# A change to a kernel

A Trainium2 kernel in raw Bass. Each change is traced through the code before it is run; then its result is given, and at the end why.

## The inputs

From the reference program:

~~~python
kernel_name = 'mk_gnn_resnorm_d2_gnn_r8_248d2e'
~~~

The reference program's inputs, by name, type and shape:

~~~text
x: float32 [6250, 256]
src: int32 [200000]
dst: int32 [200000]
edge_type_6: int32 [200000]
edge_type_64: int32 [200000]
L0_gnn_query_emb: float32 [256]
L0_gnn_Wq: float32 [256, 256]
L0_gnn_bq: float32 [256]
L0_gnn_Wk: float32 [256, 256]
L0_gnn_bk: float32 [256]
L0_gnn_Wv: float32 [256, 256]
L0_gnn_bv: float32 [256]
L0_gnn_rel_w: float32 [64, 64]
L0_gnn_Wo: float32 [256, 256]
L0_gnn_bo: float32 [256]
L0_gnn_gamma: float32 [256]
L0_gnn_beta: float32 [256]
L1_gnn_W: float32 [6, 256, 256]
L1_gnn_b: float32 [6, 256]
L1_gnn_in_proj_w: float32 [768, 256]
L1_gnn_in_proj_b: float32 [768]
L1_gnn_attn_out_w: float32 [256, 256]
L1_gnn_attn_out_b: float32 [256]
L1_gnn_proj_w: float32 [256, 256]
L1_gnn_proj_b: float32 [256]
~~~

## The kernel

This version passes the check below. Parts that the changes do not touch are left out, as marked.

~~~python
from contextlib import ExitStack
import concourse.bass as bass
from concourse import mybir
ALU = mybir.AluOpType
ACT = mybir.ActivationFunctionType
AXX = mybir.AxisListType.X
F32 = mybir.dt.float32
BF16 = mybir.dt.bfloat16
I32 = mybir.dt.int32
U16 = mybir.dt.uint16
P = 128
N = 6250
E = 200000
D = 256
H = 4
HD = D // H
R6 = 6
# ... lines 18 to 23 stand in the diff
NB = -(-N // P)
# ... lines 25 to 33 stand in the diff
SBW = 12
UN = 250
NU = N // UN
NW = NU * SBW
# ... lines 38 to 44 left out
G0, G1 = -(-K0 // P), -(-(K1 + 24) // P)
# ... lines 46 to 53 left out
    def sb(self, name, shape, dt=F32):
        return self.ctx.enter_context(self.nc.sbuf_tensor(f"{self.tag}_{name}", shape, dt))
    def ps(self, name, shape, dt=F32):
        return self.ctx.enter_context(self.nc.psum_tensor(f"{self.tag}_{name}", shape, dt))
    def sem(self, name):
        if not self.give_back:
            return self.ctx.enter_context(self.nc.semaphore(f"{self.tag}_{name}"))
        self.sems.append(self.nc.alloc_semaphore(f"{self.tag}_{name}"))
        return self.sems[-1]
# ... lines 63 to 65 left out
class Count:
    def __init__(self, sem):
        self.sem, self.n = sem, 0
    def up(self, ins):
        self.n += 1
        ins.then_inc(self.sem, 1)
        return self.n
def past(i, n):
    return not isinstance(i, int) or i >= n
# ... lines 75 to 81 stand in the diff
        ends = s.sb("ends", [P, NW], U16)
        before = s.sb("before", [P, NW], I32)
        slot = s.sb("slot", [P, NW], I32)
        ubase = s.sb("ubase", [1, NU, 2], I32)
# ... lines 86 to 89 left out
        whole = s.sb("whole", [P, NU])
# ... lines 91 to 95 left out
        of_unit = s.sb("of_unit", [NU, 3, SBW])
# ... lines 97 to 103 stand in the diff
        junk = s.sb("junk", [P, 512])
        pcol_i = s.sb("pcol_i", [P, 1], I32)
# ... lines 106 to 113 left out
        diag = [s.sb(f"diag{i}", [P, 4, P]) for i in range(2)]
        srow = s.sb("srow", [P, GB1 * P])
# ... lines 116 to 124 left out
        rng = [s.sb(f"rng{L}", [P, G1]) for L in range(2)]
# ... lines 126 to 144 stand in the diff
        kv = [s.sb(f"kv{i}", [P, KV]) for i in range(2)]
        qs = [s.sb(f"qs{i}", [P, 4, 2, 2, WQ]) for i in range(2)]
        rt = [s.sb(f"rt{i}", [R64, 4, P]) for i in range(2)]
        p_b = s.ps("pb", [P, 512])
        p_rows = s.ps("prows", [P, 512])
        p_t = s.ps("pt", [P, 512])
# ... lines 151 to 157 stand in the diff
        pe = Count(s.sem("pe_done"))
        gathered = [s.sem(f"gathered{i}") for i in range(GB0 + GB1)]
        rows_in = [s.sem(f"rows_in{i}") for i in range(G0)]
        rows0_out = s.sem("rows0_out")
        tables_out = s.sem("tables_out")
        w_in = s.sem("w_in")
        x_zero = s.sem("x_zero")
        x_in = [s.sem(f"x_in{i}") for i in range(2)]
# ... lines 166 to 170 left out
        kv_done = s.sem("kv_done")
# ... lines 172 to 174 left out
        out_q = [s.sem(f"out_q{i}") for i in range(2)]
# ... lines 176 to 182 stand in the diff
        NR = (NQ, NW)
# ... lines 184 to 186 left out
        def each(eng, body):
            body(0, 0, True, P)
            body(1, 1, True, P)
            with eng.Fori(1, NB // 2 - 1) as k:
                body(k * 2, 0, False, P)
                body(k * 2 + 1, 1, False, P)
            body(NB - 3, 0, False, P)
            body(NB - 2, 1, False, P)
            body(NB - 1, 0, False, N - (NB - 1) * P)
# ... lines 196 to 198 left out
        with nc.Block() as block:
            @block.vector
            def _(eng):
                v = nc.vector
                def link(ins):
                    eng.wait_ge(dve.sem, dve.up(ins))
                    return dve.n
# ... lines 206 to 228 left out
                def starts(L):
                    for g in range(GB[L]):
                        at = L * GB0 + g
                        eng.wait_ge(gathered[at], 16)
                        link(v.tensor_copy(found[:, :], found_i[:, at, :]))
                        link(v.tensor_scalar(junk[:, :], found[:, :], bounds[:, L, g:g + 1], 0.0,
                                             ALU.is_lt, ALU.add, accum_out=cnt2[:, L, g:g + 1]))
                    link(v.scalar_tensor_tensor(start[:, L, 0:GB[L]], crow[:, L, 0:GB[L]], 512.0, cnt2[:, L, 0:GB[L]],
                                                ALU.mult, ALU.add))
                    plan["starts", L] = diagonals(L, start[:, L, :], 0, GB[L])
                def tile_counts(L):
                    nr, cs = NR[L], CS[L]
                    product()
                    link(v.tensor_copy(srow[:, 0:P * GB[L]], p_b[:, 0:P * GB[L]]))
                    link(v.tensor_tensor(tiles[:, 0:nr], srow[:, 1:nr + 1], srow[:, 0:nr], ALU.subtract))
                    link(v.tensor_scalar(num_i[:, 0:nr], tiles[:, 0:nr], float(cs - 1), None, ALU.add))
                    link(v.tensor_scalar(shr_i[:, 0:nr], num_i[:, 0:nr], cs.bit_length() - 1, None,
                                         ALU.logical_shift_right))
# ... lines 247 to 329 left out
                def layer1_lists():
# ... lines 331 to 338 left out
                    plan["lists1"] = link(v.tensor_tensor(keep[:, 1:G1 * P], rngrow[:, 1:G1 * P],
# ... lines 340 to 349 stand in the diff
                        link(v.scalar_tensor_tensor(rf[:, 0, :], rf[:, 0, :], float(R6), rf[:, 2, :],
                                                    ALU.mult, ALU.add))
# ... lines 352 to 359 stand in the diff
                        link(v.tensor_copy(dst[:, P * g:P * g + P], p_rows[:, P * k:P * k + P]))
                    plan["taken", L, g] = dve.n
                def all_rows(L):
                    for g in range(GK[L]):
                        make_rows(L, g)
# ... lines 365 to 372 stand in the diff
                plan["ident"] = link(v.tensor_scalar(t.ident[:, :], t.iota[:, 0:P], t.col[:, 0:1], None, ALU.is_equal))
# ... lines 374 to 380 left out
                link(v.tensor_copy(heads[:, :], p_b[:, 0:HEADS]))
# ... lines 382 to 391 stand in the diff
                ranges(0)
# ... lines 393 to 401 left out
            def _(eng):
                eng.iota(pcol_i[:, :], [[0, 1]], base=0, channel_multiplier=1).then_inc(iota_done, 2)
# ... lines 404 to 427 stand in the diff
                        if g >= G0:
# ... lines 429 to 445 stand in the diff
                            eng.wait_ge(dve.sem, plan["starts", L])
                            summed(L, GB[L])
                    if SPREAD <= n < SPREAD + 3:
                        eng.wait_ge(dve.sem, plan["spread", n - SPREAD])
                        pe.up(eng.matmul(p_b[:, 0:NW], t.ones[0:NU, :], spread[:, :, :].rearrange("p u x -> p (u x)"),
                                         start=True, stop=True))
                    for L in range(2):
# ... lines 453 to 459 left out
                        if 0 <= at < GK[L]:
                            eng.wait_ge(dve.sem, plan["rows", L, at])
# ... lines 462 to 468 stand in the diff
                                     start=True, stop=True))
                def turn(i):
                    par = i % 2
                    eng.wait_ge(x_in[par], (i // 2) * 16 + 16)
# ... lines 473 to 477 left out
                def tile(i):
# ... lines 479 to 485 left out
                    for k in range(2):
                        for c in range(2):
                            mm = eng.matmul(p_q[:, P * k:P * k + P], w[:, c, 2 * D + P * k:2 * D + P * k + P],
# ... lines 489 to 495 stand in the diff
                    mm.then_inc(kv_ps, 1)
                    of_tables(2 * i + 1)
# ... lines 498 to 503 stand in the diff
                            rel[:, :], qs[par][:, :, k, :, :], start=True, stop=True)
                    mm.then_inc(r_ps, 1)
                assert ROWS[1] + G1 <= 2 * NB
# ... lines 507 to 513 stand in the diff
            @block.scalar
# ... lines 515 to 529 stand in the diff
# ... lines 530 to 533 left out
                def tile(i, par, first, rows):
# ... lines 535 to 538 left out
                    for k in range(2):
                        for e in range(2):
                            rows_ = slice(HD * e, HD * e + HD)
                            act(qs[par][rows_, :, k, e, :],
                                p_q[rows_, P * k:P * k + P].rearrange("p (w n) -> p w n", w=4),
                                ACT.Identity, bias=bq8[rows_, k:k + 1], scale=0.125).then_inc(q_done, 1)
                    if another(i):
                        enhance(i + 1, 1 - par)
# ... lines 547 to 558 stand in the diff
                    act(rt[par][:, :, :].rearrange("p w c -> p (w c)"), p_r[par][0:R64, :],
                        ACT.Copy).then_inc(rt_done, 1)
# ... lines 561 to 567 stand in the diff
                    eng.wait_ge(out_r[par], 16 * ((NB + 1 - par) // 2))
            @block.sync
# ... lines 570 to 583 stand in the diff
                    if rows < P:
                        eng.wait_ge(x_zero, 1)
                    eng.dma_start(x[par][0:rows, :], a["x"][bass.ds(i * P, rows), :]).then_inc(x_in[par], 16)
# ... lines 587 to 611 stand in the diff
                eng.wait_ge(rows0_out, 32)
                eng.wait_ge(tables_out, 16 * 7)
def attend_phase(nc, a, t):
    with ExitStack() as ctx:
        s = Scope(nc, ctx, "at", give_back=True)
        CH = 4
        GN = K0 // CH
        U = 8
# ... lines 620 to 626 stand in the diff
        row = [s.sb(f"row{i}", [P, 2 * CH * C0], BF16) for i in range(4)]
# ... lines 628 to 641 left out
        p_k = [s.ps(f"p_k{i}", [P, 512]) for i in range(2)]
# ... lines 643 to 649 left out
        row_in = [s.sem(f"row_in{i}") for i in range(4)]
# ... lines 651 to 667 left out
        cleared = s.sem("cleared")
        setup = s.sem("setup")
# ... lines 670 to 681 left out
        with nc.Block() as block:
            @block.gpsimd
            def _(eng):
                def gather(u, j, m):
# ... lines 686 to 690 left out
                    if past(u, U):
                        eng.wait_ge(o_ps, (u - U) * 2 + 2)
                        eng.sem_inc(t.pool_on, 1)
# ... lines 694 to 700 stand in the diff
            @block.sync
            def _(eng):
                eng.dma_start(bk[:, :], a["L0_gnn_bk"].rearrange("(k p) -> p k", p=P),
                              allow_slow_non_contiguous=True).then_inc(bk_in, 16)
                eng.sem_inc(stored, 1)
                def load(w, b, free):
                    if past(w, 4):
                        eng.wait_ge(rec_in, w * 8)
                    if free is not None:
                        eng.wait_ge(s_ps, free)
                    eng.dma_start(rec[:, b:b + 4, 0:P], t.q0[bass.ds(w * P, 4 * P), :].rearrange("(w p) c -> p w c", p=P)
                                  ).then_inc(rec_in, 16)
                    eng.dma_start(rec[0:R64, b:b + 4, P:2 * P],
                                  t.r0[bass.ds(w * R64, 4 * R64), :].rearrange("(w p) c -> p w c", p=R64)
                                  ).then_inc(rec_in, 16)
# ... lines 716 to 721 left out
                def values(of, w, n, top_value, low=0):
                    return nc.values_load_multi_w_load_instructions(
                        of[0:1, bass.ds(w, n)], engines=[mybir.EngineType.SP], min_val=low, max_val=top_value,
                        skip_runtime_bounds_check_because=why)[1]
# ... lines 726 to 734 left out
                def update_constants():
# ... lines 736 to 742 left out
                    eng.dma_start(t.bv[:, :], a["L0_gnn_bv"].rearrange("(k p) -> p k", p=P),
                                  allow_slow_non_contiguous=True).then_inc(t.uw_in, 16)
                    eng.dma_start(t.br[:, :], a["L1_gnn_b"].rearrange("r o -> (r o)").partition_broadcast(P)
# ... lines 746 to 755 stand in the diff
# ... lines 756 to 768 left out
            def _(eng):
                def turn_keys(u, j):
                    eng.wait_ge(kv_in[j], (u - j) * 8 + 64)
                    for k, taken in enumerate((kt_low, kt_high)):
# ... lines 773 to 779 stand in the diff
# ... lines 780 to 797 left out
                def weigh(u, j):
                    eng.wait_ge(pt_done, u + 1)
                    for b in range(2):
                        if past(u, 1):
                            eng.wait_ge(acc_done, u * CH - CH + 2 * b + 2)
                        for c in range(2 * b, 2 * b + 2):
# ... lines 804 to 810 stand in the diff
                        turn_shares(u - BEHIND, (j - BEHIND) % U)
                    if exists(u + 1) and exists(u) and not (isinstance(u, int) and u + 1 == GN):
                        turn_keys(u + 1, (j + 1) % U)
                    if exists(u):
# ... lines 815 to 821 stand in the diff
            def _(eng):
                act = nc.scalar.activation
                def load_rows(n, b):
# ... lines 825 to 832 stand in the diff
# ... lines 833 to 886 left out
            def _(eng):
                v = nc.vector
                def set_rows(m, part):
                    v.tensor_copy(idx[:, 4 * CH * part:4 * CH * part + 4 * CH], t.src0[:, bass.ds(m * 2 * CH, 4 * CH)]
                                  ).then_inc(idx_set, 1)
# ... lines 892 to 935 left out
                def group(u, j, m):
# ... lines 937 to 949 left out
# ... lines 950 to 955 stand in the diff
                eng.wait_ge(setup, 2)
                v.tensor_scalar(mask[:, :], t.iota[:, 0:WQ], col64[:, 0:1], -BIG, ALU.not_equal, ALU.mult
                                ).then_inc(setup, 1)
# ... lines 959 to 962 left out
                ins.then_inc(cleared, 1)
                v.memset(acc[:, ACCS - 1, :], 0.0).then_inc(cleared, 1)
# ... lines 965 to 973 stand in the diff
                run(eng, group)
def update_phase(nc, a, t):
# ... lines 976 to 988 stand in the diff
        rden = s.sb("rden", [P, H])
        own = s.sb("own", [P, D])
        mean = s.sb("mean", [P, D])
# ... lines 992 to 1009 left out
        p_r = [s.ps(f"pr{i}", [P, 512]) for i in range(3)]
        w_in, x_in = t.uw_in, t.ux_in
# ... lines 1012 to 1014 left out
        row_step = s.sem("row_step")
# ... lines 1016 to 1026 left out
        def each(eng, body):
            for j in range(3 * R):
                body(j, j % R, j // R, P)
            with eng.Fori(3, NB // R) as k:
                for j in range(R):
                    body(k * R + j, j, k, P)
            body(NB - 1, 0, NB // R, N - (NB - 1) * P)
        assert NB % R == 1
        with nc.Block() as block:
            @block.sync
            def _(eng):
# ... lines 1038 to 1046 left out
                def tile(i, b, k, rows):
# ... lines 1048 to 1052 left out
                    if rows < P:
# ... lines 1054 to 1070 stand in the diff
                each(eng, tile)
# ... lines 1072 to 1079 left out
            def _(eng):
                tt = nc.gpsimd.tensor_tensor
                def affine(i, b):
# ... lines 1083 to 1092 left out
                        eng.wait_ge(x1_done, (i - R) * 2 + 2)
# ... lines 1094 to 1100 stand in the diff
                    if past(i, 1):
                        affine(i - 1, (b - 1) % R)
                eng.wait_ge(w_in, 16 * 8)
# ... lines 1104 to 1155 left out
            def _(eng):
# ... lines 1157 to 1186 left out
                copy_rows(NB - 1, (NB - 1) % R)
# ... lines 1188 to 1199 stand in the diff
                    v.tensor_tensor(den[:, :].rearrange("p (k e) -> p k e", k=2), mass,
                                    none[:, :].rearrange("p (k e) -> p k e", k=2), ALU.add).then_inc(row_step, 1)
                    yield
                    eng.wait_ge(row_step, i * 5 + 2)
                    v.reciprocal(rden[:, :], den[:, :]).then_inc(row_step, 1)
# ... lines 1205 to 1213 stand in the diff
                    if past(i, 1):
                        eng.wait_ge(turned, i)
                    v.tensor_tensor(msg[:, :], mean[:, :], own[:, :], ALU.add).then_inc(msg_done, 1)
# ... lines 1217 to 1296 left out
def relate_mix_phase(nc, a, out, t):
    with ExitStack() as ctx:
        s = Scope(nc, ctx, "rm")
        SN = SBW * WN
        SR = SBW * WR
        QP = 4 * WR
        HH = SN // 2
# ... lines 1304 to 1306 left out
        BANKS, XR, OR, AR, IR = 3, 25, 15, 25, 75
        src = s.sb("src", [P, G1 * P], I32)
        row = s.sb("row", [P, G1 * P])
        keep = s.sb("keep", [P, G1 * P])
        need = s.sb("need", [1, G1 * P // 5], U16)
        ends = s.sb("ends", [1, NW], U16)
        slot = s.sb("slot", [1, NW], I32)
        ubase = s.sb("ubase", [1, 2 * NU], I32)
# ... lines 1315 to 1342 left out
        rden = [s.sb(f"rden{i}", [WR, H]) for i in range(4)]
        gd = [s.sb(f"gd{i}", [WR, H, WN]) for i in range(4)]
        gt = [s.sb(f"gt{i}", [WR, GT]) for i in range(2)]
        srow = s.sb("srow", [WR, SBW, D])
# ... lines 1347 to 1365 left out
        x_in = [s.sem(f"x_in{i}") for i in range(XR // 5)]
        hot = s.sem("hot")
        summed = s.sem("summed")
# ... lines 1369 to 1371 left out
        w_in = s.sem("w_in")
# ... lines 1373 to 1410 left out
        def each(eng, turn):
            for r in range(LEAD):
                turn(0, r, None, r - (LEAD - SBW))
            frame(turn, 0)
            with eng.Fori(1, NU - 2) as i:
                frame(turn, i)
            frame(turn, NU - 2)
            frame(turn, NU - 1)
# ... lines 1419 to 1776 left out
                def set_rows(k, n):
                    v_.tensor_copy(idx[:, 25 * n % IR:25 * n % IR + 25], src[:, bass.ds(k * CHUNKS + n * 25, 25)]
                                   ).then_inc(idx_set, 1)
                    if past(k * 3 + n, 3):
                        eng.wait_ge(hot, k * 15 + n * 5 - 10)
                    v_.tensor_copy(rw[:, 25 * n % IR:25 * n % IR + 25], row[:, bass.ds(k * CHUNKS + n * 25, 25)]
                                   ).then_inc(rw_set, 1)
# ... lines 1784 to 1920 left out
def resnorm_gnn(nc, a, out):
# ... lines 1922 to 1929 stand in the diff
        t.q0 = nc.dram_tensor("q0", [NQ * P, P], F32, kind="Internal").ap()
        t.r0 = nc.dram_tensor("r0", [NQ * R64, P], F32, kind="Internal").ap()
        t.tables1 = [nc.dram_tensor(f"tables1_{k}", [P if k < 3 else 1, width], dt, kind="Internal").ap()
                     for k, (dt, width) in enumerate(((I32, G1 * P), (F32, G1 * P), (F32, G1 * P), (U16, G1 * P),
                                                      (U16, NW), (I32, NW), (I32, 2 * NU)))]
# ... lines 1935 to 1940 left out
        t.ident = s.sb("ident", [P, P])
        t.ident_b = s.sb("ident_b", [P, P], BF16)
        t.ones = s.sb("ones", [P, P])
# ... lines 1944 to 1949 left out
            t.fresh0 = s0.sb("fresh0", [P, 2 * G0 * P])
# ... lines 1951 to 1988 left out
~~~

## The check

Each version is built for the chip and then run in the instruction-level simulator with its race detector on. The run must end, and the outputs must be finite and agree with the reference within bounds. A version can fail by a data race, a semaphore race, a deadlock, NaN or inf, wrong values, a read of memory that it has not written, or a refusal by the build. The simulator fills memory that was never written with NaN and refuses most reads of bytes that still belong to an earlier tile. The race detector takes semaphore waits and drains, with what follows from them, as order. Queue order serves between TensorE's matmuls and transposes, except in the row-tile case below; on another engine it does not order a compute instruction's write after an earlier compute instruction's read, whatever the distance. It also counts as data races, when nothing orders them, two engines on one PSUM bank and 32-partition quadrant, reads included; two matmuls from different row tiles of one tiling mode into one bank and quadrant; and two Pool instructions in which different Q7 cores both read or both write the same 16 partitions, the cores being counted from each operand's start partition. A wait on an engine's compute instruction covers its earlier compute instructions. Most reads of SBUF or PSUM bytes last written under another tensor's name are refused, padding included.

## Change 1, to the kernel above

~~~diff
--- before.py
+++ after.py
@@ -18,6 +18,9 @@
 R64 = 64
 EPAD = 392 * 512
 HEADS = -(-E // 512)
+PADS = 64
+PADW = (EPAD - E) // PADS
+assert PADS * PADW == EPAD - E
 FAR = 1 << 20
 BIG = float(2 ** 100)
 EPS = 1e-5
@@ -25,9 +28,14 @@
 C0 = 128
 WQ = 32
 NQ = NB * P // WQ
+EP = 125
+EW = E // EP
+assert EP * EW == E
 K0 = -(-(E // C0 + NQ + 1) // 8) * 8
 VP = 2 * HD + 1
-KV = D + 2 * VP
+KV = 2 * D
+KVW = KV + 32
+VAT, KAT = (15, 400), 144
 RING = 16
 WN = 21
 WR = WN * R6
@@ -75,7 +83,10 @@
 def prepare_phase(nc, a, t):
     with ExitStack() as ctx:
         s = Scope(nc, ctx, "pre", give_back=True)
-        src1 = s.sb("src1", [P, G1 * P], I32)
+        shared = s.sb("shared", [P, EW * 4], I32)
+        src1 = shared[:, 0:G1 * P]
+        win_i = shared[0:1, G1 * P:G1 * P + G0 * P]
+        rload_i = shared[0:1, G1 * P + G0 * P:G1 * P + 2 * G0 * P]
         row1 = s.sb("row1", [P, G1 * P])
         keep = s.sb("keep", [P, G1 * P])
         need = s.sb("need", [P, G1 * P], U16)
@@ -97,7 +108,8 @@
         spread = s.sb("spread", [NU, NU, SBW])
         sorted_start = s.sb("sorted_start", [P, NW])
         base = s.sb("base", [P, NW + 1])
-        pad_i = s.sb("pad_i", [2, EPAD - E], I32)
+        pad_d = s.sb("pad_d", [PADS, PADW], I32)
+        pad_e = s.sb("pad_e", [PADS, PADW, 4], I32)
         heads_i = s.sb("heads_i", [1, HEADS], I32)
         heads_r = s.sb("heads_r", [1, HEADS])
         heads = s.sb("heads", [P, HEADS])
@@ -126,19 +138,19 @@
         e0f = s.sb("e0f", [P, G1])
         e0i = [s.sb(f"e0i{L}", [P, G1], I32) for L in range(2)]
         rngneg = [s.sb(f"rngneg{L}", [P, G1]) for L in range(2)]
-        rows_i = s.sb("rows_i", [P, G0, 3, P], I32)
+        rows_i = s.sb("rows_i", [P, G0, P, 4], I32)
+        plain = rows_i[:, :, :, :].rearrange("p g e k -> p (g e k)")[0:EP, 0:4 * EW].rearrange("p (k e) -> p k e", k=4)
+        joined = shared[0:EP, :].rearrange("p (e k) -> p e k", k=4)
         rows_f = [s.sb(f"rows_f{i}", [P, 3, P]) for i in range(2)]
         rows_b = s.sb("rows_b", [P, G0, 2, C0], BF16)
         rngrow = s.sb("rngrow", [P, G1 * P + 1])
-        win = s.sb("win", [1, G0 * P])
-        win_i = s.sb("win_i", [1, G0 * P], I32)
-        rload_i = s.sb("rload_i", [1, G0 * P], I32)
+        win = row1[0:1, 0:G0 * P]
         w = s.sb("w", [P, 2, 3 * D])
         bqcol = s.sb("bqcol", [P, 2])
         bq8 = s.sb("bq8", [P, 2])
         qcol = s.sb("qcol", [P, 2])
         qcol01 = s.sb("qcol01", [P, 2])
-        relc = s.sb("relc", [P, R64])
+        relr = s.sb("relr", [R64, 2, HD])
         rel = s.sb("rel", [P, R64])
         x = [s.sb(f"x{i}", [P, D]) for i in range(2)]
         enh = [s.sb(f"enh{i}", [P, 2, P]) for i in range(2)]
@@ -151,7 +163,12 @@
         p_q = s.ps("pq", [P, 512])
         p_kv = [s.ps(f"pkv{i}", [P, 512]) for i in range(2)]
         p_r = [s.ps(f"pr{i}", [P, 512]) for i in range(2)]
-        arrays_padded = s.sem("arrays_padded")
+        dst_padded = s.sem("dst_padded")
+        arrays_in = s.sem("arrays_in")
+        joined_done = s.sem("joined_done")
+        edges_out = s.sem("edges_out")
+        rel_ps = s.sem("rel_ps")
+        rel_done = s.sem("rel_done")
         heads_in = s.sem("heads_in")
         iota_done = s.sem("iota_done")
         dve = Count(s.sem("dve_done"))
@@ -176,7 +193,7 @@
         out_r = [s.sem(f"out_r{i}") for i in range(2)]
         setup = s.sem("setup")
         W_LOADS = 6 + 1 + 1 + 2
-        names = ("src", "dst", "edge_type_6", "edge_type_64")
+        names = ("edge_type_64", "src", "dst", "edge_type_6")
         plan = {}
         GK = (G0, G1)
         GB = (GB0, GB1)
@@ -340,10 +357,11 @@
                                                           rngrow[:, 0:G1 * P - 1], ALU.is_equal))
                 def make_rows(L, g):
                     rf = rows_f[g % 2]
-                    eng.wait_ge(rows_in[g % G0], 48 * (1 + L + g // G0))
-                    link(v.tensor_copy(rf[:, :, :], rows_i[:, g % G0, :, :]))
+                    eng.wait_ge(rows_in[g % G0], 16 * (1 + L + g // G0))
+                    link(v.tensor_copy(rf[:, :, :].rearrange("p k e -> p e k"), rows_i[:, g % G0, :, L:L + 3]))
                     plan["read", L, g] = dve.n
-                    link(v.tensor_scalar(rf[:, 1, :], rf[:, 1, :], rngneg[L][:, g:g + 1], None, ALU.add))
+                    dst = rf[:, 2 - L, :]
+                    link(v.tensor_scalar(dst, dst, rngneg[L][:, g:g + 1], None, ALU.add))
                     if L == 1:
                         link(v.scalar_tensor_tensor(rf[:, 1, :], rf[:, 1, :], float(R6), rf[:, 2, :],
                                                     ALU.mult, ALU.add))
@@ -352,8 +370,8 @@
                         plan["rows", L, g] = dve.n
                     else:
                         plan["rows", L, g] = dve.n
-                        link(v.tensor_scalar(rf[:, 1, :], rf[:, 1, :], float(WQ), None, ALU.min))
-                        plan["rows_b"] = link(v.tensor_copy(rows_b[:, g, :, :], rf[:, 1:3, :]))
+                        link(v.tensor_scalar(dst, dst, float(WQ), None, ALU.min))
+                        plan["rows_b"] = link(v.tensor_copy(rows_b[:, g, :, :], rf[:, 0:3:2, :]))
                 def take_rows(L, g):
                     product()
                     for dst, k in ((t.src0, 0),) if L == 0 else ((src1, 0), (row1, 1)):
@@ -365,8 +383,9 @@
                         if g:
                             take_rows(L, g - 1)
                     take_rows(L, GK[L] - 1)
-                link(v.memset(pad_i[:, :], 0))
-                plan["pad0"] = link(v.memset(pad_i[0:1, :], FAR))
+                plan["pad_d"] = link(v.memset(pad_d[:, :], FAR))
+                link(v.memset(pad_e[:, :, :], 0))
+                plan["pad_e"] = link(v.memset(pad_e[:, :, 2:3], FAR))
                 eng.wait_ge(iota_done, 4)
                 link(v.tensor_copy(t.col[:, :], pcol_i[:, :]))
                 link(v.tensor_copy(t.iota[:, :], t.iota_i[:, :]))
@@ -382,10 +401,11 @@
                 look_up(0)
                 look_up(1)
                 starts(0)
+                starts(1)
                 tile_counts(0)
                 first_edges(0)
-                starts(1)
                 tile_counts(1)
+                eng.wait_ge(edges_out, 32)
                 sort_units()
                 first_edges(1)
                 row_bases(0)
@@ -404,24 +424,26 @@
                 eng.iota(t.iota_i[:, :], [[1, IW]], base=0, channel_multiplier=0).then_inc(iota_done, 2)
                 for par in range(2):
                     eng.memset(qs[par][:, :, :, :, :], 0.0).then_inc(setup, 1)
-                    eng.memset(kv[par][:, :], 1.0).then_inc(setup, 1)
                 eng.wait_ge(w_in, 16 * W_LOADS)
                 tsc = nc.gpsimd.tensor_scalar
                 tsc(qcol01[:, :], qcol[:, :], 0.1, None, ALU.mult).then_inc(setup, 1)
                 tsc(bq8[:, :], bqcol[:, :], 0.125, None, ALU.mult).then_inc(setup, 1)
-                tsc(rel[:, :], relc[:, :], 0.2, None, ALU.mult).then_inc(setup, 1)
-                eng.memset(t.fresh0[:, :], 0.0).then_inc(iota_done, 1)
-                eng.wait_ge(iota_done, 5)
-                eng.memset(t.fresh0[:, 0:1], -2.0 * BIG).then_inc(iota_done, 1)
-                eng.wait_ge(arrays_padded, 16 * 8)
+                eng.wait_ge(dst_padded, 32)
                 for L in range(2):
                     eng.wait_ge(dve.sem, plan["crow", L])
                     for g in range(GB[L]):
                         eng.indirect_dma_start(
                             out=found_i[:, L * GB0 + g, :], out_offset=None,
-                            in_=t.pads["dst"].rearrange("(r c) -> r c", c=512),
+                            in_=t.pad_dst.rearrange("(r c) -> r c", c=512),
                             in_offset=bass.IndirectOffsetOnAxis(ap=crow_i[:, L, g:g + 1], axis=0),
                         ).then_inc(gathered[L * GB0 + g], 16)
+                for k in range(4):
+                    eng.wait_ge(arrays_in, 16 * 4)
+                    eng.tensor_copy(joined[:, :, k], plain[:, k, :]).then_inc(joined_done, 1)
+                eng.memset(t.fresh0[:, :], 0.0).then_inc(iota_done, 1)
+                eng.wait_ge(iota_done, 5)
+                eng.memset(t.fresh0[:, 0:1], -2.0 * BIG).then_inc(iota_done, 1)
+                eng.wait_ge(edges_out, 32)
                 for L in range(2):
                     eng.wait_ge(dve.sem, plan["e0", L])
                     for g in range(GK[L]):
@@ -429,17 +451,15 @@
                             eng.wait_ge(dve.sem, plan["read", 1, g - G0])
                         elif L:
                             eng.wait_ge(dve.sem, plan["read", 0, g])
-                        for k, name in enumerate(("src", "dst", ("edge_type_64", "edge_type_6")[L])):
-                            eng.indirect_dma_start(
-                                out=rows_i[:, g % G0, k, :], out_offset=None,
-                                in_=t.pads[name].rearrange("(r c) -> r c", c=1),
-                                in_offset=bass.IndirectOffsetOnAxis(ap=e0i[L][:, g:g + 1], axis=0),
-                            ).then_inc(rows_in[g % G0], 16)
+                        eng.indirect_dma_start(
+                            out=rows_i[:, g % G0, :, :].rearrange("p e k -> p (e k)"), out_offset=None,
+                            in_=t.edges, in_offset=bass.IndirectOffsetOnAxis(ap=e0i[L][:, g:g + 1], axis=0),
+                        ).then_inc(rows_in[g % G0], 16)
                 eng.wait_ge(x_turned, NB - 2)
                 eng.memset(x[0][:, :], 0.0).then_inc(x_zero, 1)
             @block.tensor
             def _(eng):
-                STARTS, SPREAD, RANGES, ROWS = (6, 18), 22, (36, 63), (46, 72)
+                STARTS, SPREAD, RANGES, ROWS = (9, 10), 23, (36, 66), (47, 75)
                 def of_tables(n):
                     for L in range(2):
                         if n == STARTS[L]:
@@ -462,7 +482,7 @@
                             if at:
                                 eng.wait_ge(dve.sem, plan["taken", L, at - 1])
                             for k in range(1 + L):
-                                mm = eng.transpose(p_rows[:, P * k:P * k + P], rows_f[at % 2][:, k, :], t.ident[:, :])
+                                mm = eng.transpose(p_rows[:, P * k:P * k + P], rows_f[at % 2][:, 1 - L + k, :], t.ident[:, :])
                             pe.up(mm)
                 def summed(d, many):
                     pe.up(eng.matmul(p_b[:, 0:P * many], t.ones[:, :], diag[d][:, 0:many, :].rearrange("p g c -> p (g c)"),
@@ -489,7 +509,7 @@
                                             enh[par][:, c, :], start=(c == 0), stop=(c == 1))
                     mm.then_inc(q_ps, 1)
                     if i >= 2:
-                        eng.wait_ge(kv_done, i * 3 - 3)
+                        eng.wait_ge(kv_done, i - 1)
                     for k in range(2):
                         mm = eng.matmul(p_kv[par][:, :], enh[par][:, k, :], w[:, k, 0:2 * D],
                                         start=(k == 0), stop=(k == 1))
@@ -498,6 +518,8 @@
                     eng.wait_ge(q_done, i * 4 + 4)
                     if i >= 2:
                         eng.wait_ge(rt_done, i - 1)
+                    else:
+                        eng.wait_ge(rel_done, 1)
                     for k in range(2):
                         mm = eng.matmul(
                             p_r[par][0:R64, :].rearrange("p (w h n) -> p w h n", w=4, h=H)[:, :, 2 * k:2 * k + 2, :],
@@ -507,7 +529,9 @@
                 eng.wait_ge(dve.sem, plan["heads_r"])
                 pe.up(eng.matmul(p_b[:, 0:HEADS], t.ones[0:1, :], heads_r[:, :], start=True, stop=True))
                 eng.wait_ge(w_in, 16 * W_LOADS)
-                eng.wait_ge(setup, 7)
+                eng.transpose(p_r[0][:, 0:R64], relr[:, :, :].rearrange("t e d -> t (e d)"), t.ident[0:R64, 0:R64]
+                              ).then_inc(rel_ps, 1)
+                eng.wait_ge(setup, 4)
                 turn(0)
                 for i in range(NB):
                     tile(i)
@@ -515,15 +539,17 @@
             def _(eng):
                 act = nc.scalar.activation
                 for k in range(2):
-                    for j, name in enumerate(("L0_gnn_Wk", "L0_gnn_Wv", "L0_gnn_Wq")):
-                        eng.dma_start(w[:, k, D * j:D * j + D], a[name][P * k:P * k + P, :]).then_inc(w_in, 16)
+                    rows = slice(P * k, P * k + P)
+                    eng.dma_start(w[:, k, 2 * D:3 * D], a["L0_gnn_Wq"][rows, :]).then_inc(w_in, 16)
+                    eng.dma_start(w[:, k, P:P + D], a["L0_gnn_Wk"][rows, :]).then_inc(w_in, 16)
+                    eng.dma_start(w[:, k, 0:2 * D].rearrange("p (b c) -> p b c", c=P)[:, 0:4:3, :],
+                                  a["L0_gnn_Wv"][rows, :].rearrange("p (b c) -> p b c", c=P)).then_inc(w_in, 16)
                 eng.dma_start(bqcol[:, :], a["L0_gnn_bq"].rearrange("(k p) -> p k", p=P),
                               allow_slow_non_contiguous=True).then_inc(w_in, 16)
                 eng.dma_start(qcol[:, :], a["L0_gnn_query_emb"].rearrange("(k p) -> p k", p=P),
                               allow_slow_non_contiguous=True).then_inc(w_in, 16)
                 for e in range(2):
-                    eng.dma_start(relc[HD * e:HD * e + HD, :], a["L0_gnn_rel_w"].rearrange("t d -> d t"),
-                                  allow_slow_non_contiguous=True).then_inc(w_in, 16)
+                    eng.dma_start(relr[:, e, :], a["L0_gnn_rel_w"]).then_inc(w_in, 16)
                 def enhance(i, par):
                     eng.wait_ge(x_turned, i + 1)
                     if past(i, 2):
@@ -547,12 +573,7 @@
                     eng.wait_ge(kv_ps, i + 1)
                     if not first:
                         eng.wait_ge(out_kv[par], (i - par) * 8)
-                    act(kv[par][:, 0:D], p_kv[par][:, 0:D], ACT.Copy).then_inc(kv_done, 1)
-                    for e in range(2):
-                        at = (HD + 1) * e
-                        act(kv[par][:, D:KV].rearrange("p (k c) -> p k c", k=2)[:, :, at:at + HD],
-                            p_kv[par][:, D:2 * D].rearrange("p (k c) -> p k c", k=2)[:, :, HD * e:HD * e + HD],
-                            ACT.Copy).then_inc(kv_done, 1)
+                    act(kv[par][:, :], p_kv[par][:, :], ACT.Copy).then_inc(kv_done, 1)
                     eng.wait_ge(r_ps, i + 1)
                     if not first:
                         eng.wait_ge(out_r[par], (i - par) * 8)
@@ -561,7 +582,9 @@
                     eng.wait_ge(rt_done, i + 1)
                     eng.dma_start(t.r0[bass.ds(i * 4 * R64, 4 * R64), :].rearrange("(w p) c -> p w c", p=R64),
                                   rt[par][:, :, :]).then_inc(out_r[par], 16)
-                eng.wait_ge(setup, 7)
+                eng.wait_ge(rel_ps, 1)
+                act(rel[:, :], p_r[0][:, 0:R64], ACT.Copy, scale=0.2).then_inc(rel_done, 1)
+                eng.wait_ge(setup, 4)
                 enhance(0, 0)
                 each(eng, tile)
                 for par in range(2):
@@ -570,14 +593,10 @@
             def _(eng):
                 eng.dma_start(heads_i[:, :], a["dst"].rearrange("(o e) -> o e", o=1)[:, 0:E:512],
                               allow_slow_non_contiguous=True).then_inc(heads_in, 16)
-                for name in names:
-                    eng.dma_start(t.pads[name][0:E].rearrange("(p f) -> p f", p=160),
-                                  a[name].rearrange("(p f) -> p f", p=160)).then_inc(arrays_padded, 16)
-                eng.wait_ge(dve.sem, plan["pad0"])
-                for name in names:
-                    k = 0 if name == "dst" else 1
-                    eng.dma_start(t.pads[name][E:EPAD].rearrange("(o e) -> o e", o=1),
-                                  pad_i[k:k + 1, :]).then_inc(arrays_padded, 16)
+                eng.dma_start(t.pad_dst[0:E].rearrange("(p f) -> p f", p=160),
+                              a["dst"].rearrange("(p f) -> p f", p=160)).then_inc(dst_padded, 16)
+                eng.wait_ge(dve.sem, plan["pad_d"])
+                eng.dma_start(t.pad_dst[E:EPAD].rearrange("(p f) -> p f", p=PADS), pad_d[:, :]).then_inc(dst_padded, 16)
                 def load(i, par, first, rows):
                     if not first:
                         eng.wait_ge(x_turned, i - 1)
@@ -587,25 +606,47 @@
                     if past(i, 2):
                         store(i - 2, par)
                 def store(i, par):
-                    eng.wait_ge(kv_done, i * 3 + 3)
+                    eng.wait_ge(kv_done, i + 1)
                     eng.sem_inc(t.sp_on, 1)
                     eng.dma_start(t.kv[bass.ds(i * P, P), :], kv[par][:, :]).then_inc(out_kv[par], 16)
                     eng.wait_ge(q_done, i * 4 + 4)
                     eng.sem_inc(t.sp_on, 1)
                     eng.dma_start(t.q0[bass.ds(i * 4 * P, 4 * P), :].rearrange("(w p) c -> p w c", p=P),
                                   qs[par][:, :, :, :, :].rearrange("p w k e n -> p w (k e n)")).then_inc(out_q[par], 16)
-                each(eng, load)
+                def join_edges():
+                    for k, name in enumerate(names):
+                        eng.dma_start(plain[:, k, :], a[name].rearrange("(p e) -> p e", p=EP)).then_inc(arrays_in, 16)
+                    eng.wait_ge(dve.sem, plan["pad_e"])
+                    eng.dma_start(t.edges[E:EPAD, :].rearrange("(p e) k -> p (e k)", p=PADS),
+                                  pad_e[:, :, :].rearrange("p e k -> p (e k)")).then_inc(edges_out, 16)
+                def store_tables():
+                    eng.wait_ge(dve.sem, plan["rows_b"])
+                    for k in range(2):
+                        eng.dma_start(t.rows0[k, :].rearrange("(g p e) -> p g e", p=P, e=C0),
+                                      rows_b[:, :, k, :]).then_inc(rows0_out, 16)
+                    eng.wait_ge(dve.sem, plan["taken", 1, G1 - 1])
+                    for k, of in enumerate((src1, row1, keep, need, ends, slot)):
+                        rows = P if k < 3 else 1
+                        eng.dma_start(t.tables1[k][0:rows, :], of[0:rows, :]).then_inc(tables_out, 16)
+                    eng.dma_start(t.tables1[6][:, :], ubase[:, :, :].rearrange("p u e -> p (u e)")
+                                  ).then_inc(tables_out, 16)
+                load(0, 0, True, P)
+                load(1, 1, True, P)
+                join_edges()
+                for i in range(2, 6):
+                    load(i, i % 2, False, P)
+                eng.wait_ge(joined_done, 4)
+                eng.dma_start(t.edges[0:E, :].rearrange("(p e) k -> p (e k)", p=EP), shared[0:EP, :]
+                              ).then_inc(edges_out, 16)
+                with eng.Fori(3, NB // 2 - 1) as k:
+                    load(k * 2, 0, False, P)
+                    load(k * 2 + 1, 1, False, P)
+                load(NB - 3, 0, False, P)
+                store_tables()
+                load(NB - 2, 1, False, P)
+                load(NB - 1, 0, False, N - (NB - 1) * P)
                 store(NB - 2, 1)
                 store(NB - 1, 0)
-                eng.wait_ge(dve.sem, plan["rows_b"])
-                for k in range(2):
-                    eng.dma_start(t.rows0[k, :].rearrange("(g p e) -> p g e", p=P, e=C0),
-                                  rows_b[:, :, k, :]).then_inc(rows0_out, 16)
-                eng.wait_ge(dve.sem, plan["taken", 1, G1 - 1])
-                for k, of in enumerate((src1, row1, keep, need, ends, slot)):
-                    rows = P if k < 3 else 1
-                    eng.dma_start(t.tables1[k][0:rows, :], of[0:rows, :]).then_inc(tables_out, 16)
-                eng.dma_start(t.tables1[6][:, :], ubase[:, :, :].rearrange("p u e -> p (u e)")).then_inc(tables_out, 16)
                 for par in range(2):
                     eng.wait_ge(out_kv[par], 16 * ((NB + 1 - par) // 2))
                     eng.wait_ge(out_q[par], 16 * ((NB + 1 - par) // 2))
@@ -620,7 +661,7 @@
         VE = 2 * HD + 1
         BEHIND, OUT = 2, 12
         FLOOR = -float(2 ** 90)
-        kv = [s.sb(f"kv{i}", [P, CH, KV]) for i in range(U)]
+        kv = [s.sb(f"kv{i}", [P, CH, KVW]) for i in range(U)]
         idx = s.sb("idx", [P, U * CH], I32)
         rec = s.sb("rec", [P, RING, 2 * P])
         own = s.sb("own", [P, 2 * CH, 2 * P])
@@ -694,7 +735,7 @@
                     for c in range(CH):
                         o = CH * j + c
                         eng.indirect_dma_start(
-                            out=kv[j][:, c, :], out_offset=None, in_=t.kv,
+                            out=kv[j][:, c, 16:16 + KV], out_offset=None, in_=t.kv,
                             in_offset=bass.IndirectOffsetOnAxis(ap=idx[:, o:o + 1], axis=0),
                         ).then_inc(kv_in[j], 16)
                 run(eng, gather)
@@ -746,10 +787,9 @@
                                   ).then_inc(t.uw_in, 16)
                 def update_rows(i):
                     eng.dma_start(t.ux[i][:, :], a["x"][P * i:P * i + P, :]).then_inc(t.ux_in[i], 16)
-                    for e in range(2):
-                        eng.dma_start(t.uvown[i][:, :].rearrange("p (k c) -> p k c", k=2)[:, :, HD * e:HD * e + HD],
-                                      t.kv[P * i:P * i + P, D:KV].rearrange("p (k c) -> p k c", k=2)
-                                      [:, :, (HD + 1) * e:(HD + 1) * e + HD]).then_inc(t.ux_in[i], 16)
+                    eng.dma_start(t.uvown[i][:, :].rearrange("p (b c) -> p b c", c=P),
+                                  t.kv[P * i:P * i + P, :].rearrange("p (b c) -> p b c", c=P)[:, 0:4:3, :]
+                                  ).then_inc(t.ux_in[i], 16)
                 for w in range(0, RING, 4):
                     turn(w, w)
                 update_constants()
@@ -773,7 +813,7 @@
                         if past(u, 1):
                             eng.wait_ge(taken, u)
                         for c in range(CH):
-                            mm = eng.transpose(p_k[k][:, c * P:c * P + P], kv[j][:, c, P * k:P * k + P], t.ident[:, :])
+                            mm = eng.transpose(p_k[k][:, c * P:c * P + P], kv[j][:, c, KAT + P * k:KAT + P * k + P], t.ident[:, :])
                         mm.then_inc(k_ps, 1)
                 def scores(u, j):
                     eng.wait_ge(kt_low, u + 1)
@@ -804,7 +844,7 @@
                             for k in range(2):
                                 mm = eng.matmul(p_o[b][64 * k:64 * k + 64, VE * (c % 2):VE * (c % 2) + VE],
                                                 pt[j % 2][:, c, 64 * k:64 * k + 64],
-                                                kv[j][:, c, D + VE * k:D + VE * k + VE], start=True, stop=True)
+                                                kv[j][:, c, VAT[k]:VAT[k] + VE], start=True, stop=True)
                         mm.then_inc(o_ps, 1)
                 def group(u, j, m):
                     if past(u, BEHIND):
@@ -815,7 +855,7 @@
                         scores(u, j)
                     if past(u, BEHIND):
                         weigh(u - BEHIND, (j - BEHIND) % U)
-                eng.wait_ge(cleared, 5)
+                eng.wait_ge(cleared, 6)
                 turn_keys(0, 0)
                 run(eng, group)
             @block.scalar
@@ -825,8 +865,8 @@
                     if past(n, 4):
                         eng.wait_ge(hot_done, (n - 3) * 2)
                     at = bass.ds(n * 2 * CH * C0, 2 * CH * C0)
-                    eng.dma_start(row[b][0:R64, :], t.rows0[1, at].partition_broadcast(R64)).then_inc(row_in[b], 16)
-                    eng.dma_start(row[b][R64:P, :], t.rows0[0, at].partition_broadcast(P - R64)).then_inc(row_in[b], 16)
+                    eng.dma_start(row[b][0:R64, :], t.rows0[0, at].partition_broadcast(R64)).then_inc(row_in[b], 16)
+                    eng.dma_start(row[b][R64:P, :], t.rows0[1, at].partition_broadcast(P - R64)).then_inc(row_in[b], 16)
                 def take_keys(u, j):
                     eng.wait_ge(k_ps, u * 2 + 2)
                     act(kt[j % 2][:, 1, :, :].rearrange("p c e -> p (c e)"), p_k[1][:, :], ACT.Identity, bias=bk[:, 1:2]
@@ -950,6 +990,8 @@
                     if merging:
                         for c in range(CH):
                             merge(old, (j - BEHIND) % U, c)
+                for b in range(2):
+                    set_rows(2 * b, b)
                 v.tensor_scalar(half[:, :], t.col[:, 0:1], float(R64), float(-R64), ALU.is_ge, ALU.mult).then_inc(setup, 1)
                 eng.wait_ge(setup, 1)
                 v.tensor_tensor(col64[:, :], half[:, :], t.col[:, 0:1], ALU.add).then_inc(setup, 1)
@@ -965,9 +1007,11 @@
                 v.memset(top[1][:, CH - 1, 1:2], 0.0).then_inc(cleared, 1)
                 for b in range(2):
                     v.memset(cmax[b][:, :, 0], -8.0 * BIG).then_inc(cleared, 1)
-                for b in range(2):
-                    set_rows(2 * b, b)
-                eng.wait_ge(cleared, 5)
+                for i in range(U):
+                    v.memset(kv[i][:, :, VAT[0]:VAT[0] + 1], 1.0)
+                    ins = v.memset(kv[i][:, :, VAT[1] + VE - 1:VAT[1] + VE], 1.0)
+                ins.then_inc(cleared, 1)
+                eng.wait_ge(cleared, 6)
                 eng.wait_ge(bk_in, 16)
                 one_hots(0, 0)
                 take_keys(0, 0)
@@ -976,13 +1020,13 @@
     with ExitStack() as ctx:
         s = Scope(nc, ctx, "up")
         R = 3
-        VW = H * (HD + 1)
+        MASS, VALUES = 3 * VP - 1, (2 * VP - 1, VP + HD)
         wo, gamma, beta, bo, bv, wr, br = t.wo, t.gamma, t.beta, t.bo, t.bv, t.wr, t.br
         x, vown = t.ux, t.uvown
         assert len(x) == R
         eps = s.sb("eps", [P, 1])
         zero = s.sb("zero", [P, D])
-        sums = [s.sb(f"sums{i}", [P, 2 * (VP + 3)]) for i in range(R)]
+        sums = [s.sb(f"sums{i}", [P, 2 * MASS]) for i in range(R)]
         xb = [s.sb(f"xb{i}", [P, D]) for i in range(R)]
         none = s.sb("none", [P, H])
         den = s.sb("den", [P, H])
@@ -1054,17 +1098,11 @@
                         eng.wait_ge(zeroed, 3)
                     if past(i, R):
                         eng.dma_start(x[b][0:rows, :], a["x"][bass.ds(i * P, rows), :]).then_inc(x_in[b], 16)
-                    for e in range(2):
-                        at = (VP + HD) * e
-                        eng.dma_start(
-                            sums[b][:, :].rearrange("n (k c) -> n k c", k=2)[:, :, (HD + 1) * e:(HD + 1) * e + HD + 1],
-                            t.sums0[bass.ds(i * P, P), :].rearrange("n (k c) -> n k c", k=2)[:, :, at:at + HD + 1]
-                        ).then_inc(x_in[b], 16)
+                    eng.dma_start(sums[b][:, 0:H * VP], t.sums0[bass.ds(i * P, P), :]).then_inc(x_in[b], 16)
                     if past(i, R):
-                        for e in range(2):
-                            eng.dma_start(vown[b][:, :].rearrange("p (k c) -> p k c", k=2)[:, :, HD * e:HD * e + HD],
-                                          t.kv[bass.ds(i * P, P), D:KV].rearrange("p (k c) -> p k c", k=2)
-                                          [:, :, (HD + 1) * e:(HD + 1) * e + HD]).then_inc(x_in[b], 16)
+                        eng.dma_start(vown[b][:, :].rearrange("p (b c) -> p b c", c=P),
+                                      t.kv[bass.ds(i * P, P), :].rearrange("p (b c) -> p b c", c=P)[:, 0:4:3, :]
+                                      ).then_inc(x_in[b], 16)
                         store(i - R, b)
                     if past(i, STORE):
                         store_rows(i - STORE, b)
@@ -1094,7 +1132,7 @@
                     eng.wait_ge(outer_step, i * 3 + 2)
                     tt(z2[b][:, :], yb[:, :], x[b][:, :], ALU.add).then_inc(outer_step, 1)
                 def tile(i, b, k, rows):
-                    eng.wait_ge(x_in[b], k * 80 + 80)
+                    eng.wait_ge(x_in[b], k * 48 + 48)
                     if past(i, R):
                         eng.wait_ge(z_done, i - R + 1)
                     tt(xb[b][:, :], x[b][:, :], bo[:, :], ALU.add).then_inc(xb_done, 1)
@@ -1188,12 +1226,15 @@
             @block.vector
             def _(eng):
                 v = nc.vector
+                def values(b):
+                    whole = sums[b][:, :]
+                    return bass.AP(tensor=whole.tensor, offset=whole.offset + 1,
+                                   ap=[[2 * MASS, P], [VALUES[0], 2], [VALUES[1], 2], [1, HD]])
                 def mean_row(i, b, k):
-                    by_pair = sums[b][:, :].rearrange("p (k c) -> p k c", k=2)
-                    mass = by_pair[:, :, HD:HD + 2]
+                    mass = sums[b][:, :].rearrange("p (k c) -> p k c", k=2)[:, :, 0:VP + 1:VP]
                     if past(i, 1):
                         eng.wait_ge(msg_done, i)
-                    eng.wait_ge(x_in[b], k * 80 + 80)
+                    eng.wait_ge(x_in[b], k * 48 + 48)
                     v.tensor_scalar(none[:, :].rearrange("p (k e) -> p k e", k=2), mass, 0.5, None, ALU.is_lt).then_inc(row_step, 1)
                     yield
                     eng.wait_ge(row_step, i * 5 + 1)
@@ -1205,9 +1246,9 @@
                     v.tensor_scalar(own[:, :], vown[b][:, :], none[:, 0:1], None, ALU.mult).then_inc(row_step, 1)
                     yield
                     eng.wait_ge(row_step, i * 5 + 3)
-                    v.tensor_tensor(mean[:, :].rearrange("p (h d) -> p h d", h=H),
-                                    sums[b][:, :].rearrange("p (h c) -> p h c", h=H)[:, :, 0:HD],
-                                    rden[:, :].unsqueeze(2).to_broadcast([P, H, HD]), ALU.mult).then_inc(row_step, 1)
+                    v.tensor_tensor(mean[:, :].rearrange("p (k e d) -> p k e d", k=2, e=2), values(b),
+                                    rden[:, :].rearrange("p (k e) -> p k e", k=2).unsqueeze(3).to_broadcast([P, 2, 2, HD]),
+                                    ALU.mult).then_inc(row_step, 1)
                     yield
                     eng.wait_ge(row_step, i * 5 + 5)
                     eng.wait_ge(row_step, i * 5 + 4)
@@ -1922,8 +1963,8 @@
     with ExitStack() as ctx:
         s = Scope(nc, ctx, "g")
         t = Tensors()
-        t.pads = {n: nc.dram_tensor(f"pad_{n}", [EPAD], I32, kind="Internal").ap()
-                  for n in ("src", "dst", "edge_type_6", "edge_type_64")}
+        t.pad_dst = nc.dram_tensor("pad_dst", [EPAD], I32, kind="Internal").ap()
+        t.edges = nc.dram_tensor("edges", [EPAD, 4], I32, kind="Internal").ap()
         t.kv = nc.dram_tensor("kv_rows", [NB * P, KV], F32, kind="Internal").ap()
         t.rows0 = nc.dram_tensor("rows0", [2, G0 * P * C0], BF16, kind="Internal").ap()
         t.sums0 = nc.dram_tensor("sums0", [NQ * WQ, H * VP], F32, kind="Internal").ap()
~~~

### Trace

1. The diff, hunk by hunk.
- Constants: `PADS`/`PADW`, `EP`/`EW`, `KV = 2 * D`, `KVW`, `VAT`, `KAT`.
- Prepare buffers: `shared` holds `src1`, `win_i`, `rload_i` and `joined`; `rows_i` becomes `[P, G0, P, 4]` and also holds `plain`; `win` aliases `row1`; `pad_d`, `pad_e`, `relr` are new.
- Semaphores: `dst_padded`, `arrays_in`, `joined_done`, `edges_out`, `rel_ps`, `rel_done`.
- `make_rows`: one gather of four fields, new `rf` indices.
- Vector order: `starts(1)` moves ahead of `tile_counts(0)`; a wait on `edges_out` precedes `sort_units`.
- Pool: joins edges, then gathers from `t.edges`.
- TensorE: `STARTS, SPREAD, RANGES, ROWS` change, `rel` is transposed, `kv_done` counts by one.
- ScalarE: `w` layout, one kv copy, `rel` scaling. Sync: new queue order.
- Attend: kv at columns 16 to 527, ones by memset, `cleared` 6, rows0 halves swapped.
- Update: `sums`, mass and value access patterns, `x_in` 48.

2. Do the new extents fit? EPAD − E = 200704 − 200000 = 704 = 64·11, and 125·1600 = 200000. K0 = 1760, so G0 = 14. `rows_i` has 14·512 = 7168 columns against the 6400 of `plain`. `shared` has 6400 columns against G1·128 + 3584, which holds for G1 up to 22. K1 is left out; the assertion `ROWS[1] + G1 <= 2 * NB` gives only 23, so this is not settled by printed lines, though a short slice would be the only doubt.

3. Is the join ordered? Four loads make `arrays_in` 64, and each copy does `eng.wait_ge(arrays_in, 16 * 4)`. The store waits `joined_done` 4. The pad store and the main store bring `edges_out` to 32, and the Pool gathers into `rows_i` wait for 32. The overwritten `plain` has been read by then. Vector waits for `edges_out` 32 before `sort_units`; whether the unseen `first_edges(0)` touches `win_i` cannot be read here. The part of the chain that is printed holds.

4. Field order: `names` is et64, src, dst, et6. Layer 0 takes (et64, src, dst), so `rf[:, 2 - L, :]` is dst, the transpose takes `rf` 1 (src), and `rows_b` gets fields 0 and 2. `load_rows` now sends rows0[0] (et64) to the low half, as the swap requires. Layer 1 takes (src, dst, et6): dst is `rf` 1, and transposes take 0 and 1. `rows_in` counts: 16, then 32, then 48 for the wrapped slot 0 with g = 14. Agreed.

5. kv layout: `w` blocks are V0, K, K, V1, so the row is V at 0 to 127, K at 128 to 383, V at 384 to 511. Shifted by 16, K begins at 144 = `KAT`. `VAT` 15 covers a one at 15 and V0 at 16 to 143; `VAT` 400 covers V1 at 400 to 527 and a one at 528. The memsets write exactly columns 15 and 528, the gathers 16 to 527: disjoint. `cleared` rises from 5 to 6, and both waits ask for 6.

6. Update arithmetic: head masses lie at 0, 129, 258 + 128 = 386 and 387 + 128 = 515. With row 772 split at 386, `0:VP + 1:VP` gives 0, 129, 386, 515. Values: 1, 194, 258, 451; the strides 257 and 193 from offset 1 give the same four. Each tile adds x, sums and vown, or 48 in `x_in`. These agree.

7. `rel`: the transpose of `relr` [64, 128] lands in `p_r[0][:, 0:R64]`; ScalarE waits `rel_ps` and raises `rel_done`; TensorE waits for `rel_done` before the first two p_r matmuls. Setup counts are 2 + 2 = 4. `kv_done` at tile i ≥ 2 needs i − 1, one per tile, which frees the bank of tile i − 2. All closed.

8. The moved `starts(1)`. Who protects `p_b`? It is one bank, `p_b = s.ps("pb", [P, 512])`. `summed(d, many)` writes `p_b[:, 0:P * many]` for either layer, and `tile_counts(L)` reads it: `link(v.tensor_copy(srow[:, 0:P * GB[L]], p_b[:, 0:P * GB[L]]))`. TensorE waits only `eng.wait_ge(dve.sem, plan["starts", L])` before `summed`.

In the old order Vector ran starts(0), tile_counts(0), first_edges(0), starts(1). Each is linked, so plan["starts", 1] was a larger dve count than the copy out of `p_b` in tile_counts(0). The wait for starts(1) therefore covered that read.

In the new order Vector runs starts(0), starts(1), tile_counts(0). plan["starts", 1] is now smaller than the count of that copy.

9. The trip by hand. At n = 9, in tile 4 after the kv matmul, TensorE waits for starts(0), and `summed(0)` writes `p_b`. At n = 10, in tile 5, it waits for starts(1), and `summed(1)` overwrites the same bank. Vector's `product()` in tile_counts(0) precedes its copy, but nothing tells TensorE that the copy is over. The wait at n = 10 can be met before the copy starts, as starts(1) uses no product: its printed body uses gathered rows and ends in `diagonals`.

10. Could another path order them? Between n = 9 and n = 10 the printed TensorE waits are `q_done` and `rt_done` (raised by ScalarE); `kv_done` (raised by ScalarE) and `x_in` (raised by the sync queue) are waited for before n = 9 in tile 4. Sync's queue here waits `pad_d`, `pad_e`, then `x_turned`, `kv_done`, `q_done` and then `joined_done`. Pool's joins wait `plan["crow", L]` and `arrays_in`, both before tile_counts. None follows Vector's copy. Lines 479 to 485 of `tile` are left out and unchanged, so no new wait is added there by this diff. The other users of `p_b` are later: SPREAD at 23 still waits plan["spread"], which follows both tile_counts.

11. What does the detector see? A VectorE read of `p_b` and a TensorE write of the same bytes, with no semaphore from the read to the write. The Trainium skill's PSUM page says TensorE write against VectorE read on one bank and quadrant is a collision with no hardware arbitration, whatever the distance. If TensorE wins, tile_counts(0) would also take layer 1's sums, but the unordered pair comes first.

12. Deadlock, briefly: `store_tables` stands before load(47) and needs the last layer 1 rows, about n = 75 + G1 − 1; if G1 is near 15 this is tile 44, whose x is loaded already. Nothing stops the run ahead of n = 10.

13. Weighing: the layout, counts and join agree in print. The `p_b` pair is unordered on every schedule, early in the prepare phase, and is met before any wrong value could reach an output. The forecast is a data race on `p_b` between `summed(1)` and the copy in `tile_counts(0)`. The remaining doubt is an ordering wait in unseen lines of `tile`.

Verdict before the run: it fails with a data race (chance of passing: 12 in 100).

### Result

The version failed with a data race.

~~~text
PsumBankConflict: PSUM bank conflict (core 0): DVE READ(pre_pb) and the earlier PE WRITE(pre_pb) both use PSUM bank 0, partitions 0-31, and nothing orders them: the earlier instruction is PE instruction #56 and engine DVE is only synchronized with PE instructions through #53.
Prior Instruction I-1093 :  PE Matmult wait:S[pre_dve_done]>=42 out=[dt.float32@pre_pb_set:[[512, 128], [1, 384]]] in=[dt.float32@pre_diag1_set:[[512, 128], [1, 384]], dt.float32@g_ones_set:[[128, 128], [1, 128]]] start_tensor_calc=True stop_tensor_calc=True tile_size=(128, 128) tile_position=(0, 0)  update:S[pre_pe_done]++1
Current Instruction I-145 : DVE TensorCopy wait:S[pre_pe_done]>=2 out=[dt.float32@pre_srow_set:[[384, 128], [1, 256]]] in=[dt.float32@pre_pb_set:[[512, 128], [1, 256]]]  update:S[pre_dve_done]++1
~~~

## Trying a fix

Step 8 found this. In the message PE #56, waiting pre_dve_done>=42, is `summed(1)` (384 columns); I-145 is the 256-column copy in `tile_counts(0)`. TensorE must wait for that copy; a wait there keeps the moved `starts(1)`.

~~~diff
--- before.py
+++ after.py
@@ -257,5 +257,5 @@
                     nr, cs = NR[L], CS[L]
                     product()
-                    link(v.tensor_copy(srow[:, 0:P * GB[L]], p_b[:, 0:P * GB[L]]))
+                    plan["srow_read", L] = link(v.tensor_copy(srow[:, 0:P * GB[L]], p_b[:, 0:P * GB[L]]))
                     link(v.tensor_tensor(tiles[:, 0:nr], srow[:, 1:nr + 1], srow[:, 0:nr], ALU.subtract))
                     link(v.tensor_scalar(num_i[:, 0:nr], tiles[:, 0:nr], float(cs - 1), None, ALU.add))
@@ -464,5 +464,5 @@
                     for L in range(2):
                         if n == STARTS[L]:
-                            eng.wait_ge(dve.sem, plan["starts", L])
+                            eng.wait_ge(dve.sem, plan["srow_read", 0] if L else plan["starts", 0])
                             summed(L, GB[L])
                     if SPREAD <= n < SPREAD + 3:
~~~

For layer 1 the wait now counts the copy out of `p_b`, which follows `starts(1)` on VectorE, so both are covered. No cycle arises: the copy needs only `summed(0)`, issued at n = 9, and the `edges_out` wait comes later. The remaining risk is a second fault in unseen lines, likely `first_edges(0)` touching `win_i` in `shared` before the join is stored, or the late `store_tables`. Chance of passing: 80 in 100.

The patched version passed the check.

The run confirms that the wait clears the conflict and that no second fault shows in the simulator; it was not run on a chip. The patch cures it, giving up only `summed(1)` ahead of layer 0's copy. "needs only `summed(0)`" is false: the linked `starts(1)`, with its `gathered` waits, comes first. Moving `starts(1)` back behind `tile_counts(0)` is another place to mend (not run), but it takes back that part of the change.

## Why change 1 failed

What protected these lines before the change was Vector's order: `tile_counts(0)` and its linked copy stood before `starts(1)`, so the wait for `plan["starts", 1]` also covered the read of `p_b`.

The deciding rule, that two engines on one bank and quadrant need an order, is in the check and in the Trainium skill's PSUM page. By that page a chip is harmed when they overlap: error 1004 and wrong reads. Without overlap, a matmul that lands first still gives layer 0 the other layer's sums (not run).

The trace in hindsight. Steps 8 and 9 decided it.

Step 11 is false in "whatever the distance": the PSUM page speaks of access at the same time.

Step 10 is false in "The other users of `p_b` are later": the heads matmul writes `p_b` before `summed(0)`. Vector's linked copy of it into `heads` comes before `starts(0)`, so the verdict does not change.

Step 2 left G1 open and step 3 left `first_edges(0)` open; both rest on left-out lines. Step 10 also rests partly on left-out lines in `tile`, and step 12 on a guessed G1. The message of the failed run settles the doubt in step 10, and the patched version's pass settles the others for the simulator.

To carry over. When a step on one engine is moved earlier, recheck every wait that uses its count: it may have covered a read or a write that the step has now passed, here the read of a PSUM bank that two layers share.
